# A change to a kernel

A Trainium2 kernel in raw Bass. Each change is traced through the code before it is run; then its result is given, and at the end why.

## The inputs

From the reference program:

~~~python
kernel_name = 'mk_perceiver_d4_seqx_r8_7ef273'
~~~

The reference program's inputs, by name, type and shape:

~~~text
x: float32 [64, 32, 128]
ctx_1024: float32 [64, 257, 128]
L0_xattn_W1: float32 [128, 128]
L0_xattn_b1: float32 [128]
L0_xattn_W2: float32 [128, 128]
L0_xattn_b2: float32 [128]
L0_xattn_gamma: float32 [128]
L0_xattn_beta: float32 [128]
L0_attn_A_log: float32 [128, 16]
L0_attn_D_param: float32 [128]
L0_attn_W_delta: float32 [128, 128]
L0_attn_b_delta: float32 [128]
L0_attn_W_B: float32 [128, 16]
L0_attn_W_C: float32 [128, 16]
L0_attn_W_router: float32 [128, 4]
L0_attn_Wg: float32 [4, 128, 256]
L0_attn_Wu: float32 [4, 128, 256]
L0_attn_Wd: float32 [4, 256, 128]
L0_attn_wn_exp: float32 [4, 256]
L0_attn_norm_w: float32 [128]
L0_ffn_router_w: float32 [128, 4]
L0_ffn_router_b: float32 [4]
L0_ffn_wq: float32 [4, 128, 128]
L0_ffn_bq: float32 [4, 128]
L0_ffn_wk: float32 [4, 128, 128]
L0_ffn_bk: float32 [4, 128]
L0_ffn_wv: float32 [4, 128, 128]
L0_ffn_bv: float32 [4, 128]
L0_ffn_wo: float32 [4, 128, 128]
L0_ffn_bo: float32 [4, 128]
L1_xattn_edge_index: int32 [2, 16]
L1_xattn_Wq: float32 [128, 128]
L1_xattn_bq: float32 [128]
L1_xattn_Wk: float32 [128, 128]
L1_xattn_bk: float32 [128]
L1_xattn_Wv: float32 [128, 128]
L1_xattn_bv: float32 [128]
L1_attn_w_q: float32 [128, 128]
L1_attn_w_k: float32 [128, 128]
L1_attn_w_v: float32 [128, 128]
L1_attn_w_o: float32 [128, 128]
L1_ffn_w12: float32 [8, 256, 128]
L1_ffn_w3: float32 [8, 128, 128]
L1_ffn_shared_w1: float32 [512, 128]
L1_ffn_shared_w2: float32 [512, 128]
L1_ffn_shared_w3: float32 [128, 512]
L1_ffn_router_w: float32 [8, 128]
L1_ffn_expert_bias: float32 [8]
L2_xattn_hW: float32 [128, 128]
L2_xattn_hb: float32 [128]
L2_xattn_cW: float32 [128, 128]
L2_xattn_cb: float32 [128]
L2_xattn_qW: float32 [128, 128]
L2_xattn_qb: float32 [128]
L2_xattn_kW: float32 [128, 128]
L2_xattn_kb: float32 [128]
L2_xattn_vW: float32 [128, 128]
L2_xattn_vb: float32 [128]
L2_xattn_oW: float32 [128, 128]
L2_xattn_ob: float32 [128]
L2_attn_wq: float32 [128, 128]
L2_attn_bq: float32 [128]
L2_attn_wk: float32 [128, 128]
L2_attn_bk: float32 [128]
L2_attn_wv: float32 [128, 128]
L2_attn_bv: float32 [128]
L2_attn_wo: float32 [128, 128]
L2_attn_bo: float32 [128]
L2_ffn_gate_w: float32 [16, 128]
L2_ffn_w1: float32 [16, 128, 512]
L2_ffn_w2: float32 [16, 512, 128]
L3_xattn_ln1_g: float32 [128]
L3_xattn_ln1_b: float32 [128]
L3_xattn_ln2_g: float32 [128]
L3_xattn_ln2_b: float32 [128]
L3_xattn_Wq: float32 [128, 1024]
L3_xattn_Wkv: float32 [128, 2048]
L3_xattn_Wo: float32 [1024, 128]
L3_attn_w_qkvw: float32 [128, 512]
L3_attn_w_out: float32 [128, 128]
L3_ffn_ln1_g: float32 [128]
L3_ffn_ln1_b: float32 [128]
L3_ffn_ln2_g: float32 [128]
L3_ffn_ln2_b: float32 [128]
L3_ffn_Wq: float32 [128, 128]
L3_ffn_Wk: float32 [128, 128]
L3_ffn_Wv: float32 [128, 128]
L3_ffn_Wo: float32 [128, 128]
L3_ffn_Wg: float32 [128, 8]
L3_ffn_W1: float32 [8, 128, 512]
L3_ffn_b1: float32 [8, 512]
L3_ffn_W2: float32 [8, 512, 128]
L3_ffn_b2: float32 [8, 128]
~~~

## The kernel

This version passes the check below. Parts that the changes do not touch are left out, as marked.

~~~python
from contextlib import ExitStack
import numpy as np
import concourse.bass as bass
from concourse import mybir
F32 = mybir.dt.float32
BF16 = mybir.dt.bfloat16
I32 = mybir.dt.int32
ALU = mybir.AluOpType
ACT = mybir.ActivationFunctionType
AXX = mybir.AxisListType.X
P = 128
NB, S, D = 64, 32, 128
NTOK = NB * S
NT = NTOK // P
BT = P // S
NQ = 4
QW = NTOK // NQ
# ... lines 18 to 62 left out
    def done(self, name, key, by=1):
        t, sem = self.tally, f"{self.engine}_{work_of(name)}"
        self.count[sem] = self.count.get(sem, 0) + by
        assert not t.dry or (name, key) not in t.at, (name, key)
        t.at[name, key] = sem, self.count[sem]
        return t.sem(sem), by
# ... lines 69 to 71 left out
    def prev(self):
        return f"{self.engine}_step", self.n
    def due(self, *events):
        out = {}
        for event in events:
            if event is None:
                continue
            name, key = event
            if any(isinstance(k, int) and k < 0 for k in (key if isinstance(key, tuple) else (key,))):
                continue
            sem, value = ("any", 1) if self.tally.dry else self.tally.at[event]
            if value > max(self.seen.get(sem, 0), out.get(sem, 0)):
                out[sem] = value
        if self.tally.dry:
            return []
        self.seen.update(out)
        return [(self.tally.sem(sem), value) for sem, value in out.items()]
class Region:
    def __init__(self, arena, lo, hi):
        self.arena, self.lo, self.at, self.hi = arena, lo, lo, hi
    def take(self, *shape, parts=P):
        n = int(np.prod(shape))
# ... lines 94 to 122 left out
CONST_PACK = [("ident", P), ("ones", P), ("upto", P), ("block", P), ("headmask", HG), ("rowmask", BT),
              ("causal", S), ("ramp", S), ("rowid", S), ("slotbase", 16), ("minus_half", 1), ("select", 32), ("headsum", S),
              ("eps_root", 1), ("answer", 2 * NT), ("region", 8), ("number", 40)]
# ... lines 126 to 137 left out
def quarter(ap, q):
    return ap[:, 4 * q:4 * q + 4, :]
# ... lines 140 to 143 left out
def cut(q):
    return slice(QW * q, QW * q + QW)
class Ground:
    def __init__(self, nc, stack, t):
# ... lines 148 to 152 left out
        self.XT = keep.take(NTOK)
# ... lines 154 to 175 left out
def norm_stats_dve(e, T, tag, q, src, eps, small, ready=None, twice=False, by_act=False, key=None):
# ... lines 177 to 204 left out
def norm_apply_dve(e, T, tag, q, dst, src, small, gamma=None, beta=None, twice=False, key=None):
# ... lines 206 to 228 left out
def norm_dve(e, T, tag, dst, src, eps, small, ready=None, gamma=None, beta=None, twice=False):
# ... lines 230 to 241 left out
def norm_pool(e, T, g, tag, small, twice=False, qs=range(NQ)):
# ... lines 243 to 246 left out
    norm_pool(e, T, g, tag, small, qs=(q,))
# ... lines 248 to 272 left out
def cols_pe(e, T, g, tag, src, free, banks, ready=None, warm=(0, 0, 0, 0), qs=range(NQ)):
# ... lines 274 to 291 left out
def cols_act(e, T, g, tag, dst, banks, by_position=False, qs=range(0, NQ, 2)):
# ... lines 293 to 297 left out
def cols_dve(e, T, g, tag, dst, banks, by_position=False, qs=range(1, NQ, 2)):
# ... lines 299 to 303 left out
def lin_pe(e, T, g, tag, w_, src, free, banks, ready, qs=range(NQ)):
# ... lines 305 to 311 left out
def lin_act(e, T, g, tag, dst, banks, bias=None, qs=range(0, NQ, 2)):
# ... lines 313 to 321 left out
def lin_dve(e, T, g, tag, dst, banks, bias=None, qs=range(1, NQ, 2)):
# ... lines 323 to 331 left out
def rows_pe(e, T, g, tag, src, w_, q, b, free, ready, after):
# ... lines 333 to 335 left out
    for j in range(4):
        at = QW * q + P * j
# ... lines 338 to 406 left out
def rows_to_x_dve(e, T, g, tag, b, q, bias=None, tmp=None):
# ... lines 408 to 428 left out
        norm_pool(e, T, self.g, self.n, self.g.small, qs=(q,))
    def start_dve(self, e, T, by_position=False):
# ... lines 431 to 437 left out
    def start_pe(self, e, T, free, fill=None):
# ... lines 439 to 443 left out
        cols_pe(e, T, g, self.n, g.XN, free, range(4), warm=warm, qs=range(NQ - 1))
        if fill is not None:
            fill()
        cols_pe(e, T, g, self.n, g.XN, free, range(4), warm=warm, qs=(NQ - 1,))
    def start_act(self, e, T, by_position=False):
# ... lines 449 to 500 left out
    def pe(self, e, T, free, ready, more, steps, idle, first=None):
# ... lines 502 to 566 left out
    def act(self, e, T, more, steps, first=None):
# ... lines 568 to 639 left out
class L0Cross(Layer):
    n, STEPS, COLS = 0, NT + 9, (3, 4, 6, 7)
    STATS_AT, ROOT_AT, ROWS_AT = {19: (0,), 21: (1, 2), 24: (3,)}, {20: (0,), 21: (1, 2)}, {21: (0,), 23: (1, 2)}
    def __init__(self, g):
# ... lines 644 to 646 left out
        self.x = CrossAttention(g, 0, room, g.XT, 1.0 / float(np.sqrt(np.float32(D) + np.float32(1e-8))), self.O, NT, turned=True)
        self.tmp, self.small2 = room.take(NT, D), room.take(NT, 8)
        self.oT, self.hT = room.take(NTOK), room.take(NTOK)
# ... lines 650 to 690 left out
        cols_act(e, T, g, 0, g.XT, self.COLS, qs=(0,))
# ... lines 692 to 774 left out
class L0Attn(Layer):
# ... lines 776 to 778 left out
    def __init__(self, g):
# ... lines 780 to 782 left out
        self.delta, self.dab, self.negA = room.take(NTOK), room.take(NTOK), room.take(SN)
        self.parts = room.take(NTOK // 2).bitcast(BF16)
        self.select = room.take(SN).bitcast(BF16)
        self.rest = [room.take(QW) for _ in range(2)]
        self.Ar, self.Ur = room.take(RING, QW), room.take(RING, QW)
# ... lines 788 to 794 left out
        self.sg, self.gT, self.sq = ([room.take(2, QW) for _ in range(2)] for _ in range(3))
        self.wd = room.take(E * 2, D)
        self.squares = self.delta.rearrange("p (t d) -> p t d", d=D)
        assert S * 10.0 * np.sqrt(D) < 1.0e4
# ... lines 799 to 818 left out
    def pe(self, e, T):
# ... lines 820 to 872 left out
        for i in range(self.STEPS):
# ... lines 874 to 894 left out
            if q is not None:
                for w in T.due(free[self.DB]):
                    e.wait_ge(*w)
                for k in range(4):
                    at = QW * q + P * k
# ... lines 900 to 1265 left out
    def pe(self, e, T, free, fill=None):
# ... lines 1267 to 1316 left out
    def dve(self, e, T, fill=None):
# ... lines 1318 to 1368 left out
    def act(self, e, T, fill=None):
# ... lines 1370 to 1406 left out
class HeadStream:
# ... lines 1408 to 1423 left out
    def done(self, m):
        x, i = divmod(m - 6, NT)
        return (x, i // 4) if i % 4 == 0 and 0 <= x < len(self.parts) else None
    def pe(self, e, T, free, more):
# ... lines 1428 to 1472 left out
        def back(m):
# ... lines 1474 to 1476 left out
        for m in range(self.N + 3):
            if m < self.N:
                scores(m)
            if 0 <= m - 3 < self.N:
                back(m - 3)
# ... lines 1482 to 1566 left out
    def pool(self, e, T, more, first=None, then=None):
# ... lines 1568 to 1593 left out
class L0Ffn(Layer):
    n, E, unread = 2, 4, 8
    def __init__(self, g):
# ... lines 1597 to 1599 left out
        self.qT, self.OT = [g.XN.rearrange("p t d -> p (t d)"), room.take(NTOK)], room.take(NTOK)
        self.kT = [room.take(NTOK) for _ in range(2)]
# ... lines 1602 to 1748 left out
class L1Cross(Layer):
    n, STEPS = 3, NT + 4
    def __init__(self, g):
        self.g = g
        room = g.room(3)
        self.qT, self.kqT, self.qb = room.take(NTOK), room.take(NTOK), room.take(NT)
# ... lines 1755 to 1812 left out
class L2Cross(Layer):
    n, STEPS, unread = 6, NT + 6, 3
    def __init__(self, g):
        self.g = g
        room = g.room(6)
        self.hT, self.qT, self.cqT = room.take(NTOK), room.take(NTOK), room.take(NTOK)
        self.qb, self.kc = room.take(NT), room.take(1)
        self.O = g.XN
        self.scale = float(1.0 / np.sqrt(np.float32(D)))
# ... lines 1822 to 1924 left out
class GatedExperts:
    def __init__(self, g, tag, room, experts, n_hidden, down, gate):
        self.g, self.tag, self.n_hidden, self.down, self.gate = g, tag, n_hidden, down, gate
        self.places = [(x, q) for x in experts for q in range(NQ)]
        self.hT = [room.take(n_hidden, QW) for _ in range(2)]
# ... lines 1930 to 1957 left out
class L1Attn(Layer):
    n = 4
    KINDS = ("k", "q")
    def __init__(self, g):
        self.g = g
        room = g.room(4)
        self.dst = [room.take(NTOK), room.take(NTOK)]
        self.rows, self.ms = [room.take(NT, D) for _ in range(2)], [room.take(NT, H) for _ in range(2)]
        self.squares = [room.take(4 * H, HD) for _ in range(2)]
        self.OT = room.take(NTOK)
        self.heads = HeadStream(g, 4, room, [(self.dst[1], self.dst[0], lambda q: [cols("a1_q", q)], lambda q: [cols("a1_k", q)],
                                              g.W["a1_wvT"], None)], g.XT, float(1.0 / np.sqrt(np.float32(HD))), self.OT,
# ... lines 1970 to 2059 left out
class L1Ffn(Layer):
    n, E, HS = 5, 8, 512
    def __init__(self, g):
# ... lines 2063 to 2068 left out
        self.sg = [room.take(QW) for _ in range(3)]
# ... lines 2070 to 2091 left out
        before = None
# ... lines 2093 to 2157 left out
        before = None
# ... lines 2159 to 2177 left out
class L2Attn(Layer):
    n = 7
    KEEP = min(S, max(1, int(np.log(S))))
    def __init__(self, g):
# ... lines 2182 to 2184 left out
        self.qT, self.kT, self.OT = room.take(NTOK), room.take(NTOK), room.take(NTOK)
        self.heads = HeadAttention(g, 7, room, self.qT, self.kT, lambda q: [lin("a2_q", q), lin("a2_k", q)], g.XT, W["a2_wvT"],
                                   float(np.float32(1.0) / np.sqrt(np.float32(HD))), self.OT, bias_row=W["a2_bv"], keepall=True)
# ... lines 2188 to 2200 left out
        for b, src, ready, name, after in ((0, h.mx.rearrange("p t h -> p (t h)"), ("h_less", (7, NT - 1)), "a2_best_turned", "a2_best"),
                                           (1, self.sel.rearrange("p a s -> p (a s)"), ("a2_sel", 0), "a2_sel_turned", "a2_chosen")):
# ... lines 2203 to 2267 left out
class L2Ffn(Layer):
    n, E, F = 8, 16, 512
    CAP = int(1.25 * NTOK / 16)
# ... lines 2271 to 2273 left out
    def __init__(self, g):
# ... lines 2275 to 2278 left out
        self.back, self.slot, self.gate = room.take(NT, D), room.take(NT).bitcast(I32), room.take(NT)
# ... lines 2280 to 2288 left out
        self.before = [room.take(NT, E), room.take(NT, E)]
        self.beforeh = room.take(NT * E // 2).bitcast(BF16)
        self.slotf = room.take(NT)
        self.rows = room.take(self.NST, D)
# ... lines 2293 to 2363 left out
        self.after.free = free
# ... lines 2365 to 2383 left out
    def pool(self, e, T):
        g, t = self.g, self.g.t
        self.start_pool(e, T)
        e.memset(self.back, 0.0).then_inc(*T.done("f2_cleared", 0))
# ... lines 2388 to 2397 left out
        for i in range(NT):
            e.indirect_dma_start(self.back[:, i, :], None, t["slots_out"][:, :],
# ... lines 2400 to 2406 left out
    def dve_add(self, e, T, t):
# ... lines 2408 to 2410 left out
        e.scalar_tensor_tensor(out=g.X[:, t, :], in0=self.back[:, t, :], scalar=self.gate[:, t:t + 1], in1=g.X[:, t, :],
# ... lines 2412 to 2427 left out
        before, other = self.before
# ... lines 2429 to 2483 left out
class L3Cross(Layer):
# ... lines 2485 to 2538 left out
    def answer(self, n):
# ... lines 2540 to 2691 left out
    def pe(self, e, T):
# ... lines 2693 to 2750 left out
        def thirds(m):
            for w in T.due(("k3_p3", m), self.latents_in(m)):
                e.wait_ge(*w)
            for h in range(2):
# ... lines 2755 to 2757 left out
                free[6 + h] = self.answer(2 * m + h)
        def project(i):
            for w in T.due(free[5], self.answer(BT * i + 2), self.answer(BT * i + 3), ("x3_folded", 7)):
# ... lines 2761 to 2977 left out
class L3Attn(Layer):
# ... lines 2979 to 2991 left out
    def __init__(self, g):
# ... lines 2993 to 3013 left out
        self.yT = [room.take(QW) for _ in range(NQ)]
        self.back = [g.XT[:, cut(q)].rearrange("p (c d) -> p c d", c=4) for q in range(NQ)]
# ... lines 3016 to 3055 left out
    def store(self, e, T, q, half=None):
# ... lines 3057 to 3069 left out
    def fetch(self, e, T, q, half=None):
        for w in T.due((f"m3_back{q}", (half, "out", 3, 1))):
            e.wait_ge(*w)
        for c in range(4):
            e.dma_start(self.back[q][:, c, :], self.g.t["mixed"][c][self.BG * q:self.BG * q + self.BG].rearrange(
# ... lines 3075 to 3104 left out
    def pe(self, e, T):
# ... lines 3106 to 3108 left out
        def turn_back(q, b):
            for w in T.due(free[b], (f"m3_back{q}", 3)):
                e.wait_ge(*w)
            for c in range(4):
                m = e.transpose(PS[:, b, P * c:P * c + P], self.back[q][:, c, :], g.C["ident"])
# ... lines 3114 to 3407 left out
class L3Ffn(Layer):
    n, ends, E, F, K = 11, 12, 8, 512, 2
    ROW = D + 2
    TILES = (2 * NTOK - E) // P + E
# ... lines 3412 to 3415 left out
    def __init__(self, g):
# ... lines 3417 to 3419 left out
        self.small, self.hr = early.take(NT, 8), early.take(NT, D)
        room = Region(g.arena, g.MID_LO, ARENA - self.EARLY)
        self.qT, self.kT, self.OT = room.take(NTOK), room.take(NTOK), room.take(NTOK)
        self.heads = HeadStream(g, 11, room, [(self.qT, self.kT, lambda q: [lin("f3_q", q)], lambda q: [lin("f3_k", q)], W["f3_Wv"], None)],
                                g.XT, float(1.0 / np.sqrt(np.float32(HD))), self.OT)
        self.fill = room.take(NT, self.ROW)
        self.rows = [room.take(NT, self.ROW) for _ in range(2)]
        self.logits, self.probs = room.take(NT, E), room.take(NT, E)
        self.sel, self.key = [room.take(NT, E) for _ in range(2)], room.take(4, E)
        self.both = room.take(NT * E // 2).bitcast(BF16).rearrange("p (t e) -> p t e", e=E)
        self.run, self.runh = room.take(NT + 1, E), room.take(NT * E // 2).bitcast(BF16).rearrange("p (t e) -> p t e", e=E)
        self.upto, self.ones = room.take(P // 2).bitcast(BF16), room.take(P // 2).bitcast(BF16)
        self.top, self.first, self.place = [room.take(4) for _ in range(2)], room.take(4), room.take(4, E)
        self.ex, self.den, self.slotf = room.take(NT), room.take(4), room.take(4)
        self.slot = [room.take(NT).bitcast(I32) for _ in range(2)]
        self.count, self.tiles, self.end, self.skip = (room.take(1, parts=E) for _ in range(4))
        self.full, self.past = room.take(NT, parts=E), room.take(self.TILES, parts=E)
        self.listf, self.list = room.take(self.TILES, parts=1), room.take(self.TILES, parts=1).bitcast(I32)
        self.w = [room.take(self.WIDTH) for _ in range(self.RING)]
        self.x = [room.take(self.ROW) for _ in range(self.SLOTS)]
        self.xT, self.hT, self.y = [room.take(P) for _ in range(2)], [room.take(4, P) for _ in range(3)], [room.take(D) for _ in range(4)]
        self.wT = room.take(NTOK, parts=E)
        self.back = [ap.rearrange("p (t d) -> p t d", d=D) for ap in (self.qT, self.kT)]
    def begin_dve(self, e, T, q):
        norm_stats_dve(e, T, "f3_h", 0, self.g.X[:, q::NQ, :], 1e-5, self.small[:, q::NQ, :], twice=True, key=q)
    def begin_pool(self, e, T, q):
        root_pool(e, T, self.g, self.small[:, q::NQ, 0:2], ("f3_h", q), ("norm_var", ("f3_h", q)))
    def begin_rows_dve(self, e, T, q):
        W = self.g.W
        norm_apply_dve(e, T, "f3_h", 0, self.hr[:, q::NQ, :], self.g.X[:, q::NQ, :], self.small[:, q::NQ, :], W["f3_g1"], W["f3_b1"],
                       twice=True, key=q)
    def once(self, e, T, quarters):
        for q in quarters:
            for t in range(4 * q, 4 * q + 4):
                i = e.tensor_scalar(self.g.XN[:, t, :], self.g.X[:, t, :], self.small[:, t, 6:7], self.small[:, t, 0:1],
                                    ALU.subtract, ALU.mult)
            i.then_inc(*T.done("normed", (11, q)))
    def half(self, e, T):
        fence_before(e, T, self.n + 1)
    def since(self, m, n):
        x = self.heads.done(m - n)
        return x[1] if x is not None and x[1] < NQ - 1 else None
    def normed(self, q):
        return "normed", ("f3_m", q)
    def loaded(self, k):
        return f"f3_tile{k % self.SLOTS}", k
    def weighed(self, k):
        return f"f3_weights{k % self.RING}", k
    def sp(self, e, T):
        g, t, E = self.g, self.g.t, self.E
        lists = t["lists"].rearrange("(a p) w -> a p w", p=P)
        fence_before(e, T, self.n)
        for w in T.due(("f3_zero", 0)):
            e.wait_ge(*w)
        for x in range(E):
            e.dma_start(t["lists"][NTOK * x:NTOK * x + NTOK, :].rearrange("(p a) w -> p a w", p=P),
                        self.fill).then_inc(*T.done("f3_slots_in", x, 16))
        e.dma_start(lists[NT * E], self.fill[:, 0, :]).then_inc(*T.done("f3_slots_in", E, 16))
        def weights(k):
            for w in T.due(("f3_down", k - self.RING)):
                e.wait_ge(*w)
            at = e.value_load(self.list[0:1, k:k + 1], min_val=0, max_val=NT * E)
            x = g.nc.s_assert_within(at >> 4, 0, E)
            e.dma_start(self.w[k % self.RING], t["f3_w"][bass.DynSlice(x, 1)].rearrange("a p f -> (a p) f")).then_inc(
                *T.done(*self.weighed(k), 16))
            return at
        def rows(k, at):
            j = k - self.SLOTS
            for w in T.due(("f3_rows_out", j), (f"f3_gathered{j % 4}", j)):
                e.wait_ge(*w)
            e.dma_start(self.x[k % self.SLOTS], lists[bass.DynSlice(at, 1)].rearrange("a p w -> (a p) w")).then_inc(*T.done(*self.loaded(k), 16))
        for w in T.due(("f3_list", 0)):
            e.wait_ge(*w)
        at = [weights(k) for k in range(self.LEAD)]
        for w in T.due(("f3_scattered", 2 * NT - 1)):
            e.wait_ge(*w)
        for k in range(self.LEAD):
            rows(k, at[k])
        for k in range(self.LEAD, self.TILES):
            rows(k, weights(k))
# ... lines 3500 to 3509 stand in the diff
                e.wait_ge(*w)
            e.dma_start(out[QW * q:QW * q + QW, :].rearrange("(a p) d -> p a d", p=P), quarter(g.X, q)).then_inc(*T.done("out", q, 16))
    def pe(self, e, T):
        g, W, E, C, free = self.g, self.g.W, self.E, self.g.C, dict.fromkeys(range(8))
        fence_before(e, T, self.n)
        cols_pe(e, T, g, "f3_h", self.hr, free, range(4), lambda q: [("normed", ("f3_h", x)) for x in range(NQ)], warm=(2, 0, 0, 0))
        lin_pe(e, T, g, "f3_q", W["f3_Wq"], g.XT, free, range(4, 8), lambda q: [cols("f3_h", q)])
        lin_pe(e, T, g, "f3_k", W["f3_Wk"], g.XT, free, range(4), lambda q: [cols("f3_h", q)])
        def turn_rows(q):
            cols_pe(e, T, g, "f3_m", self.rows[0][:, :, 0:D], free, (self.BANKS[q][0],), qs=(q,))
            free[self.BANKS[q][0]] = ("cols_act", ("f3_m", q))
        def route(q):
            rows_pe(e, T, g, "f3_r", g.XT, W["f3_Wg"], q, self.BANKS[q][1], free, [("cols_act", ("f3_m", q))], ("f3_logit", q))
        def locate(q):
            at, b = slice(4 * q, 4 * q + 4), self.BANKS[q][2]
            for w in T.due(free[b], ("f3_counts", q)):
                e.wait_ge(*w)
            e.matmul(g.PS[:, b, 0:4 * E], self.upto, self.both[:, at], start=True, stop=False)
            e.matmul(g.PS[:, b, 0:4 * E], self.ones, self.runh[:, at], start=False, stop=True).then_inc(*T.done("f3_located", q))
            free[b] = ("f3_place", q)
        def more(m):
            if self.heads.done(m) is not None:
                q = self.heads.done(m)[1]
                rows_pe(e, T, g, "f3_o", self.OT, W["f3_Wo"], q, self.heads.BANK, free, [self.heads.output(0, q)],
                        ("f3_second", q))
            if self.since(m, 2) is not None:
                turn_rows(self.since(m, 2))
            if self.since(m, 3) is not None:
                route(self.since(m, 3))
            if self.since(m, 5) in range(2):
                locate(self.since(m, 5))
        self.heads.pe(e, T, free, more)
        e.drain().then_inc(*T.done("left_pe", self.n))
        free = dict.fromkeys(range(8))
        self.half(e, T)
        locate(2)
        turn_rows(3)
        route(3)
        locate(3)
        for name, out, left, right, before in (("count", g.PS[0:E, 4, 0:1], self.run[:, NT, :], C["ones"][:, 0:1], ("f3_counts", NQ - 1)),
                                               ("end", g.PS[0:E, 4, 0:1], C["upto"][0:E, 0:E], self.tiles, ("f3_tiles", 0)),
                                               ("list", g.PS[0:1, 4, 0:self.TILES], self.skip, self.past, ("f3_past", 0))):
            for w in T.due(free[4], before):
                e.wait_ge(*w)
            e.matmul(out, left, right, start=True, stop=True).then_inc(*T.done("f3_located", name))
            free[4] = (f"f3_{name}", 0)
        for q in range(NQ):
            for w in T.due(free[4 + q], ("f3_gates", q)):
                e.wait_ge(*w)
            for j in range(4):
                k = e.transpose(g.PS[0:E, 4 + q, P * j:P * j + P], self.probs[:, 4 * q + j, :], C["ident"])
            k.then_inc(*T.done("f3_gates_turned", q))
            free[4 + q] = ("f3_wT", q)
        for q in range(NQ):
            rows_pe(e, T, g, "f3_b", self.wT, W["f3_bo"][0:E, :], q, q, free, [("f3_wT", q)], ("rows_read", ("f3_b", q)))
        def turn(k):
            b = k % 2
            for w in T.due(free[b], self.loaded(k)):
                e.wait_ge(*w)
            e.transpose(g.PS[:, b, 0:P], self.x[k % self.SLOTS][:, 0:D], C["ident"]).then_inc(*T.done("f3_turned", k))
            free[b] = ("f3_sT_dve", k)
        def hidden(k):
            b = 2 + k % 2
            for w in T.due(free[b], self.weighed(k), ("f3_sT_dve", k)):
                e.wait_ge(*w)
            for f in range(4):
                i = e.matmul(g.PS[:, b, P * f:P * f + P], self.w[k % self.RING][:, P * f:P * f + P], self.xT[k % 2], start=True, stop=True)
            i.then_inc(*T.done("f3_hidden", k))
            free[b] = ("f3_gelu", k)
        def down(k):
            b, w2 = 4 + k % 2, self.w[k % self.RING][:, self.F:self.F + 4 * D]
            for w in T.due(free[b], ("f3_gelu", k)):
                e.wait_ge(*w)
            for f in range(4):
                i = e.matmul(g.PS[:, b, 0:D], self.hT[k % 3][:, f, :], w2[:, D * f:D * f + D], start=f == 0, stop=f == 3)
            i.then_inc(*T.done("f3_down", k))
            free[b] = ("f3_rows_out", k)
        idle_pe(e, T, g, free, 6, 2)
        turn(0)
        for k in range(self.TILES + 2):
# ... lines 3590 to 3632 left out
    def pool(self, e, T):
# ... lines 3634 to 3640 left out
        for c in range(self.K):
            i = e.tensor_copy(self.rows[c][:, :, D + 1].bitcast(I32), g.C["answer"][:, NT * c:NT * c + NT])
        i.then_inc(*T.done("f3_select", 0))
        def scatter(q, tiles):
            for w in T.due(("f3_slot", q), ("f3_parts", q), self.normed(q), ("f3_slots_in", self.E), ("f3_select", 0)):
                e.wait_ge(*w)
            for i in tiles:
                for c in range(self.K):
                    at = self.slot[c].bitcast(mybir.dt.uint32)[:, i:i + 1]
                    e.indirect_dma_start(t["lists"][:, :], bass.IndirectOffsetOnAxis(ap=at, axis=0), self.rows[c][:, i, :], None,
                                         bounds_check=NTOK * self.E - 1, oob_is_err=False).then_inc(*T.done("f3_scattered", 2 * i + c, 16))
# ... lines 3652 to 3664 left out
        for k in range(self.TILES):
# ... lines 3666 to 3668 left out
            e.indirect_dma_start(t["answers"][:, :], bass.IndirectOffsetOnAxis(ap=at, axis=0), self.y[k % 4], None,
                                 bounds_check=2 * NTOK - 1, oob_is_err=False).then_inc(*T.done(f"f3_gathered{k % 4}", k, 16))
    def pick(self, e, T, q):
# ... lines 3672 to 3678 left out
        for c in range(self.K):
# ... lines 3680 to 3708 left out
    def spot(self, e, T, q):
# ... lines 3710 to 3714 left out
        for c in range(self.K):
# ... lines 3716 to 3729 left out
        g1, g2 = (self.rows[c][:, at, D] for c in range(self.K))
# ... lines 3731 to 3751 left out
        for w in T.due(("f3_end", 0)):
            e.wait_ge(*w)
        e.tensor_scalar(self.past, g.C["number"][0:E, 0:self.TILES], self.end, None, ALU.is_ge).then_inc(*T.done("f3_past", 0))
        for w in T.due(("f3_located", "list")):
            e.wait_ge(*w)
        e.tensor_tensor(self.listf, g.PS[0:1, 4, 0:self.TILES], g.C["number"][0:1, 0:self.TILES], ALU.add).then_inc(*T.step())
        for w in T.due(T.prev()):
            e.wait_ge(*w)
        e.tensor_scalar(self.list, self.listf, float(NT * E), None, ALU.min).then_inc(*T.done("f3_list", 0))
    def gates(self, e, T, q):
        g, wide, x = self.g, [P, 4, self.E], quarter(self.g.X, q)
        g1, g2 = (self.rows[c][:, 4 * q:4 * q + 4, D] for c in range(self.K))
        p, a, b = quarter(self.probs, q), quarter(self.sel[0], q), quarter(self.sel[1], q)
        e.tensor_tensor(a, a, spread(g1, wide, 2), ALU.mult).then_inc(*T.step())
        e.tensor_tensor(b, b, spread(g2, wide, 2), ALU.mult).then_inc(*T.step())
        for w in T.due(T.prev()):
            e.wait_ge(*w)
        e.tensor_tensor(p, a, b, ALU.add).then_inc(*T.done("f3_gates", q))
        e.tensor_tensor(x, x, quarter(g.XN, q), ALU.add).then_inc(*T.step())
    def dve(self, e, T):
        g, W = self.g, self.g.W
        fence_before(e, T, self.n)
        self.begin_rows_dve(e, T, NQ - 1)
        self.once(e, T, range(2))
        cols_dve(e, T, g, "f3_h", g.XT, range(4))
        self.once(e, T, range(2, NQ))
        lin_dve(e, T, g, "f3_q", self.qT, range(4, 8))
        lin_dve(e, T, g, "f3_k", self.kT, range(4))
        e.memset(self.run[:, 0, :], 0.0).then_inc(*T.step())
        e.tensor_copy(self.upto, g.C["upto"])
        e.tensor_copy(self.ones, g.C["ones"])
        def stats(q):
            norm_stats_dve(e, T, "f3_m", q, g.XN, 1e-5, self.small)
        def rows(q):
            norm_apply_dve(e, T, "f3_m", q, self.rows[0][:, :, 0:D], g.XN, self.small, W["f3_g2"], W["f3_b2"])
        def more(m):
            if self.heads.done(m) is not None:
                q = self.heads.done(m)[1]
                x = quarter(g.XN, q)
                for w in T.due(("rows_out", ("f3_o", q))):
                    e.wait_ge(*w)
                e.tensor_tensor(x, four(g.PS[:, self.heads.BANK, :]), x, ALU.add).then_inc(*T.done("f3_second", q))
                for w in T.due(("f3_second", q)):
                    e.wait_ge(*w)
                stats(q)
            if self.since(m, 1) is not None:
                rows(self.since(m, 1))
            if self.since(m, 3) is not None:
                self.pick(e, T, self.since(m, 3))
            if self.since(m, 5) in range(2):
                self.spot(e, T, self.since(m, 5))
        self.heads.dve(e, T, more)
        e.drain().then_inc(*T.done("left_dve", self.n))
        self.half(e, T)
        rows(3)
        self.spot(e, T, 2)
        self.pick(e, T, 3)
        self.spot(e, T, 3)
        self.tile_list(e, T)
        for q in range(NQ):
            self.gates(e, T, q)
        for q in range(NQ):
            x = quarter(g.X, q)
            for w in T.due(("rows_out", ("f3_b", q)), T.prev()):
                e.wait_ge(*w)
            e.tensor_tensor(x, four(g.PS[:, q, :]), x, ALU.add).then_inc(*T.done("rows_read", ("f3_b", q)))
        def turned(k):
            for w in T.due(("f3_turned", k), ("f3_hidden", k - 2)):
                e.wait_ge(*w)
            e.tensor_copy(self.xT[k % 2], g.PS[:, k % 2, 0:P]).then_inc(*T.done("f3_sT_dve", k))
        turned(0)
        for k in range(self.TILES + 2):
            if k + 1 < self.TILES:
                turned(k + 1)
            if k >= 2:
                j = k - 2
                for w in T.due(("f3_down", j), (f"f3_gathered{j % 4}", j - 4)):
                    e.wait_ge(*w)
                e.tensor_scalar(self.y[j % 4], g.PS[:, 4 + j % 2, 0:D], self.x[j % self.SLOTS][:, D:D + 1], None,
                                ALU.mult).then_inc(*T.done("f3_rows_out", j))
# ... lines 3832 to 3838 stand in the diff
def weights_in(n):
    return [("in_weights", "mid")] * (3 <= n) + [("in_weights", "late")] * (9 <= n)
def tensor_program(e, T, layers):
    for x in layers:
        for w in T.due(*weights_in(x.n)):
            e.wait_ge(*w)
        x.pe(e, T)
        e.drain().then_inc(*T.done("left_pe", x.ends))
def vector_program(e, T, layers):
    for x in layers:
        for w in T.due(*weights_in(x.n)):
            e.wait_ge(*w)
        x.dve(e, T)
        e.drain().then_inc(*T.done("left_dve", x.ends))
def scalar_program(e, T, layers):
    for x in layers:
        for w in T.due(*weights_in(x.n)):
            e.wait_ge(*w)
        x.act(e, T)
        e.drain().then_inc(*T.done("left_act", x.ends))
def pool_program(e, T, layers):
    for x in layers:
        for w in T.due(*weights_in(x.n)):
            e.wait_ge(*w)
        x.pool(e, T)
        e.drain().then_inc(*T.done("left_pool", x.ends))
def sync_program(e, T, layers, g):
    t = g.t
    for x in layers:
        if x.n == 2:
            fence_before(e, T, 2)
            e.dma_start(g.mid_words, t["mid"]).then_inc(*T.done("in_weights", "mid", 16))
        if x.n == 4:
            fence_before(e, T, 4)
            e.dma_start(g.late_words, t["late"]).then_inc(*T.done("in_weights", "late", 16))
        x.sp(e, T)
    for w in T.due(*((f"left_{x}", layers[-1].ends) for x in ("pe", "dve", "act", "pool"))):
        e.wait_ge(*w)
    for w in T.due(*(("out", q) for q in range(NQ)), *((f"in_x{q}", 0) for q in range(NQ)), ("in_const", 0), ("in_weights", "first"), ("in_weights", "mid"), ("in_weights", "late"),
                   ("f2_slots_in", "zero"), ("f2_slots_in", "rows"), *((f"f2_gathered{q}", 4 * q + 3) for q in range(NQ)), ("f2_scattered", NT - 1),
                   *((f"x3_v3{q}", (q, 1)) for q in range(NQ)), ("x3_last_in", 0), *((f"m3_back{c}", 0) for c in range(4))):
        e.wait_ge(*w)
def program(nc, t, out):
    with ExitStack() as stack:
        g = Ground(nc, stack, t)
        layers = [x(g) for x in LAYERS]
        layers[11].out = out
        layers[10].after = layers[11]
        layers[8].after, layers[9].before, layers[9].inner = layers[9], layers[8], layers[10]
        layers[10].around = layers[9]
        for x in range(7):
            layers[x].follower, layers[x + 1].begun = layers[x + 1], True
        tally = Tally(nc, stack)
        dry = Dry()
        tensor_program(dry, View(tally, "pe"), layers)
        vector_program(dry, View(tally, "dve"), layers)
        scalar_program(dry, View(tally, "act"), layers)
        pool_program(dry, View(tally, "pool"), layers)
        sync_program(dry, View(tally, "sp"), layers, g)
        tally.dry = False
        block = stack.enter_context(nc.Block())
        @block.tensor
        def _(e):
            tensor_program(e, View(tally, "pe"), layers)
        @block.vector
        def _(e):
            vector_program(e, View(tally, "dve"), layers)
        @block.scalar
        def _(e):
            scalar_program(e, View(tally, "act"), layers)
        @block.gpsimd
        def _(e):
            pool_program(e, View(tally, "pool"), layers)
        @block.sync
        def _(e):
            sync_program(e, View(tally, "sp"), layers, g)
def constants():
    p = np.arange(P)
    rows = {
        "ident": np.eye(P),
        "ones": np.ones((P, P)),
        "upto": p[:, None] <= p[None, :],
        "block": p[:, None] // S == p[None, :] // S,
        "headmask": (p[:, None] // HD) % HG == np.arange(HG),
        "rowmask": p[:, None] // S == np.arange(BT),
        "causal": p[:, None] % S <= np.arange(S)[None, :],
        "ramp": np.broadcast_to(S - np.arange(S), (P, S)),
# ... lines 3926 to 3932 stand in the diff
        "slotbase": np.broadcast_to(np.arange(16) * int(1.25 * NTOK / 16), (P, 16)),
    }
    return np.concatenate([np.asarray(rows[n], np.float32) for n, _ in CONST_PACK], axis=1)
def kernel(**inputs):
    import concourse.bacc as bacc
    from concourse.bass_utils import run_bass_kernel_spmd
    a = {k: np.asarray(v) for k, v in inputs.items()}
    def col(v):
        return v.reshape(P, 1)
    def row(v):
        return np.broadcast_to(v.reshape(1, -1), (P, v.size))
    def stacked(w):
        return w.transpose(1, 0, 2).reshape(P, -1)
    def deep(w):
        return w.reshape(w.shape[0], -1, P, w.shape[-1]).transpose(2, 0, 1, 3).reshape(P, -1)
    def pad(w):
        return np.concatenate([w, np.zeros((P - w.shape[0],) + w.shape[1:], w.dtype)], axis=0)
    def pad8(w):
        return np.concatenate([w, np.zeros((1,) + w.shape[1:], w.dtype)], axis=0)
    Wkv = a["L3_xattn_Wkv"]
    def heads_T(w):
        return w.reshape(P, 16, 64).transpose(2, 1, 0).reshape(64, -1)
    parts = {
        "x0_W1": a["L0_xattn_W1"], "x0_W2": a["L0_xattn_W2"], "x0_b1": col(a["L0_xattn_b1"]),
        "x0_b2": row(a["L0_xattn_b2"]), "x0_gamma": row(a["L0_xattn_gamma"]), "x0_beta": row(a["L0_xattn_beta"]),
        "a0_A": a["L0_attn_A_log"], "a0_D": col(a["L0_attn_D_param"]), "a0_Wdelta": a["L0_attn_W_delta"],
        "a0_bdelta": col(a["L0_attn_b_delta"]),
        "a0_WBC": np.concatenate([a["L0_attn_W_B"], a["L0_attn_W_C"]] * 3, axis=1),
        "a0_Wr": a["L0_attn_W_router"], "a0_Wg": stacked(a["L0_attn_Wg"]), "a0_Wu": stacked(a["L0_attn_Wu"]),
        "a0_Wd": deep(a["L0_attn_Wd"]), "a0_wn": a["L0_attn_wn_exp"].reshape(8, P).T,
        "a0_normw": row(a["L0_attn_norm_w"]),
        "f0_rw": a["L0_ffn_router_w"], "f0_rb": row(a["L0_ffn_router_b"]), "f0_wq": stacked(a["L0_ffn_wq"]),
        "f0_wk": stacked(a["L0_ffn_wk"]), "f0_wv": stacked(a["L0_ffn_wv"]), "f0_wo": stacked(a["L0_ffn_wo"]),
        "f0_bq": a["L0_ffn_bq"].T, "f0_bk": a["L0_ffn_bk"].T, "f0_bv": a["L0_ffn_bv"].T, "f0_bo": row(a["L0_ffn_bo"]),
        "x1_WqT": a["L1_xattn_Wq"].T, "x1_Wk": a["L1_xattn_Wk"], "x1_WvT": a["L1_xattn_Wv"].T,
        "x1_bq": col(a["L1_xattn_bq"]), "x1_bk": col(a["L1_xattn_bk"]), "x1_bv": row(a["L1_xattn_bv"]),
        "a1_wqT": a["L1_attn_w_q"].T, "a1_wkT": a["L1_attn_w_k"].T, "a1_wvT": a["L1_attn_w_v"].T,
        "a1_woT": a["L1_attn_w_o"].T,
        "f1_w12T": a["L1_ffn_w12"].transpose(2, 0, 1).reshape(P, -1),
        "f1_w3T": a["L1_ffn_w3"].transpose(2, 0, 1).reshape(P, -1),
        "f1_s1T": a["L1_ffn_shared_w1"].T, "f1_s2T": a["L1_ffn_shared_w2"].T,
        "f1_s3T": deep(a["L1_ffn_shared_w3"].T[None]), "f1_rwT": a["L1_ffn_router_w"].T,
        "f1_eb": row(a["L1_ffn_expert_bias"]),
        "x2_hWT": a["L2_xattn_hW"].T, "x2_cW": a["L2_xattn_cW"], "x2_cWT": a["L2_xattn_cW"].T,
        "x2_qWT": a["L2_xattn_qW"].T, "x2_kW": a["L2_xattn_kW"], "x2_kWT": a["L2_xattn_kW"].T,
        "x2_vWT": a["L2_xattn_vW"].T, "x2_oWT": a["L2_xattn_oW"].T, "x2_hb": col(a["L2_xattn_hb"]),
        "x2_cb": col(a["L2_xattn_cb"]), "x2_qb": col(a["L2_xattn_qb"]), "x2_kb": col(a["L2_xattn_kb"]),
        "x2_vb": col(a["L2_xattn_vb"]), "x2_ob": row(a["L2_xattn_ob"]),
        "a2_wqT": a["L2_attn_wq"].T, "a2_wkT": a["L2_attn_wk"].T, "a2_wvT": a["L2_attn_wv"].T,
        "a2_woT": a["L2_attn_wo"].T, "a2_bq": col(a["L2_attn_bq"]), "a2_bk": col(a["L2_attn_bk"]),
        "a2_bv": row(a["L2_attn_bv"]), "a2_bo": row(a["L2_attn_bo"]), "f2_gwT": a["L2_ffn_gate_w"].T,
        "x3_g1": row(a["L3_xattn_ln1_g"]), "x3_b1": row(a["L3_xattn_ln1_b"]), "x3_g2": row(a["L3_xattn_ln2_g"]),
        "x3_b2": row(a["L3_xattn_ln2_b"]),
        "x3_left": np.concatenate([heads_T(a["L3_xattn_Wq"]), heads_T(Wkv[:, 1024:2048])], axis=0),
        "x3_right": np.concatenate([heads_T(Wkv[:, 0:1024]),
                                    a["L3_xattn_Wo"].reshape(16, 64, D).transpose(1, 0, 2).reshape(64, -1)], axis=0),
        "a3_w": a["L3_attn_w_qkvw"], "a3_wo": a["L3_attn_w_out"],
        "f3_g1": row(a["L3_ffn_ln1_g"]), "f3_b1": row(a["L3_ffn_ln1_b"]), "f3_g2": row(a["L3_ffn_ln2_g"]),
        "f3_b2": row(a["L3_ffn_ln2_b"]),
        "f3_Wq": a["L3_ffn_Wq"], "f3_Wk": a["L3_ffn_Wk"], "f3_Wv": a["L3_ffn_Wv"], "f3_Wo": a["L3_ffn_Wo"],
        "f3_Wg": a["L3_ffn_Wg"], "f3_bo": pad(a["L3_ffn_b2"]),
    }
    ctx = a["ctx_1024"]
    rows = ctx[:, 0:UA].reshape(NT, BT, 2, P, D)
    keys = ctx.reshape(NT, BT, U, D).transpose(0, 3, 1, 2)
    arrays = {
        "x": a["x"].reshape(NTOK, D),
        "const": constants(),
        "w0": np.concatenate([parts[n] for n, _ in L0_PACK], axis=1),
        "mid": np.concatenate([parts[n] for n, _ in MID_PACK], axis=1),
        "late": np.concatenate([parts[n] for n, _ in LATE_PACK], axis=1),
        "ctx": np.concatenate([keys[:, :, 0:2].reshape(NT, P, -1), keys[:, :, 2:, UA], rows.transpose(0, 3, 1, 2, 4).reshape(NT, P, -1),
                               np.repeat(ctx[:, UA], S, axis=0).reshape(NT, P, D), keys[:, :, 2:].reshape(NT, P, -1)], axis=2),
        "ctx_last": ctx[:, UA],
        "f3_w": pad8(np.concatenate([a["L3_ffn_W1"], a["L3_ffn_W2"].reshape(8, 4, P, D).transpose(0, 2, 1, 3).reshape(8, P, -1),
                                     a["L3_ffn_b1"].reshape(8, 4, P).transpose(0, 2, 1)], axis=2)),
        "f2_w1": a["L2_ffn_w1"],
        "f2_w2": a["L2_ffn_w2"].reshape(16, 4, P, D).transpose(0, 2, 1, 3).reshape(16, P, -1),
    }
    arrays = {k: np.ascontiguousarray(v) for k, v in arrays.items()}
    nc = bacc.Bacc("TRN2", target_bir_lowering=False, num_devices=1)
    t = {k: nc.dram_tensor(f"in_{k}", v.shape, F32, kind="ExternalInput").ap() for k, v in arrays.items()}
    nslot = 16 * int(1.25 * NTOK / 16)
    for name, shape in (("slots_in", (nslot, D)), ("slots_out", (nslot, D)), ("lat_rows", (NTOK, D)),
                        ("last_rows", (NB, D)), ("mixed", (4, NB, S * S)),
                        ("lists", (8 * NTOK + P, D + 2)), ("answers", (2 * NTOK, D))):
# ... lines 4019 to 4023 left out
~~~

## The check

Each version is built for the chip and then run in the instruction-level simulator with its race detector on. The run must end, and the outputs must be finite and agree with the reference within bounds. A version can fail by a data race, a semaphore race, a deadlock, NaN or inf, wrong values, a read of memory that it has not written, or a refusal by the build. The simulator fills memory that was never written with NaN and refuses most reads of bytes that still belong to an earlier tile.

## Change 1, to the kernel above

~~~diff
--- before.py
+++ after.py
@@ -3500,10 +3500,10 @@
         for k in range(self.TILES - 4, self.TILES):
             for w in T.due((f"f3_gathered{k % 4}", k)):
                 e.wait_ge(*w)
+        rows = t["answers"].rearrange("(c p a) d -> c p a d", c=self.K, a=NT)
         for q in range(NQ):
             for c in range(self.K):
-                e.dma_start(quarter(self.back[c], q), t["answers"][NTOK * c + QW * q:NTOK * c + QW * q + QW, :].rearrange(
-                    "(a p) d -> p a d", p=P)).then_inc(*T.done(f"f3_back{q}", (q, c), 16))
+                e.dma_start(quarter(self.back[c], q), rows[c, :, 4 * q:4 * q + 4, :]).then_inc(*T.done(f"f3_back{q}", (q, c), 16))
         out = self.out.rearrange("b s d -> (b s) d")
         for q in range(NQ):
             for w in T.due(("f3_final", q)):
@@ -3832,7 +3832,7 @@
         for q in range(NQ):
             x = quarter(g.X, q)
             for c in range(self.K):
-                for w in T.due((f"f3_back{q}", (q, 1)), T.prev()):
+                for w in T.due((f"f3_back{q}", (q, c)), T.prev()):
                     e.wait_ge(*w)
                 e.tensor_tensor(x, x, quarter(self.back[c], q), ALU.add).then_inc(*(T.done("f3_final", q) if c else T.step()))
 LAYERS = (L0Cross, L0Attn, L0Ffn, L1Cross, L1Attn, L1Ffn, L2Cross, L2Attn, L2Ffn, L3Cross, L3Attn, L3Ffn)
@@ -3926,7 +3926,7 @@
         "rowid": p[:, None] % S == np.arange(S),
         "headsum": p[:, None] // S == np.arange(S)[None, :] // HD,
         "minus_half": np.full((P, 1), -0.5),
-        "answer": np.arange(2 * NT)[None, :] * P + np.arange(P)[:, None],
+        "answer": np.arange(2 * NT)[None, :] // NT * NTOK + np.arange(P)[:, None] * NT + np.arange(2 * NT)[None, :] % NT,
         "region": np.broadcast_to(np.arange(8) * NTOK, (P, 8)), "number": np.broadcast_to(np.arange(40), (P, 40)),
         "eps_root": np.full((P, 1), 1.1920929e-07),
         "select": (p[:, None] % 32 == np.arange(32)) & (p[:, None] < 96),
~~~

### Trace

1. Hunks in order.
 - `sp`, line 3500: a new local `rows`, a four-axis view of DRAM `answers` (4096 x 128). The eight loads into `self.back[c]` read `rows[c, :, 4 * q:4 * q + 4, :]`; names `f3_back{q}` and keys `(q, c)` are unchanged.
 - `dve`, line 3832: the wait key goes from `(q, 1)` to `(q, c)`.
 - `constants`, line 3926: the `"answer"` values are permuted, with the same shape of 128 x 32.

2. Name check. `def rows(k, at)` is already local to `sp`. Does the rebinding break its calls? The last call is `rows(k, weights(k))` in the loop up to `self.TILES`, which ends before the new assignment. Each `sp` call makes its own locals, so the dry pass and the real pass both run `def rows` again. It closes there.

3. The view. With c=2 and a=16, p = 4096/32 = 128. Row index = 2048c + 16p + a. For q=0, c=0, p=0 the rows are 0..3; for q=2, c=1, p=5 they are 2048+80+8..11 = 2136..2139; for q=3, c=1, p=127 they are 4092..4095, the last row exactly. The destination `quarter(self.back[c], q)` is [128, 4, 128], the same shape. Partitions come from dim 0 on the SBUF side, and the last dim is contiguous.

4. The constant. Column j, partition p holds (j//16)*2048 + 16p + j%16. For j=0, p=127 it is 2032; j=17, p=0 gives 2049; j=31, p=127 gives 4095. The pool program copies `g.C["answer"][:, NT * c:NT * c + NT]` into column D+1 of `self.rows[c]`, so token (p, t) of choice c is addressed to row 2048c + 16p + t. Step 3 reads exactly that row for partition p, tile t. Values stay unique and below the bound `2 * NTOK - 1` = 4095, and are exact in fp32. Any reader of this constant in omitted lines cannot be checked; the printed use agrees with the view.

5. Are the answers landed before the loads? `sp` still waits `f3_gathered{k % 4}` for the last four k. Each earlier scatter on the same name is awaited by `turned`'s loop through `("f3_gathered{j % 4}", j - 4)` before `self.y[j % 4]` is rewritten, so at most one scatter per name is in flight. The new read of `answers` is ordered.

6. The moved wait. `done` does `self.count[sem] = self.count.get(sem, 0) + by`, and the semaphore is chosen from `work_of(name)`, with no key in it. Both loads of a quarter use the name `f3_back{q}`, so both raise one semaphore. If nothing earlier counted there, q=0, c=0 records 16 and c=1 records 32. Whatever `work_of` strips, the two keys share a semaphore, 16 apart.

7. Does anything hold the second load until the first lands? The loop body is `e.dma_start(...)` for c=0, then at once for c=1, with no `wait_ge` between. Both are in flight together. The Vector program used to ask for (q, 1), the full 32, which only both complete loads can supply. Now for c=0 it asks for 16.

8. Run on q=0. Load c=0 can have raised the count by 10 while c=1 has raised it by 6: the wait at 16 is met, and `tensor_tensor(x, x, quarter(self.back[0], 0), ALU.add)` reads bytes that six engines of load c=0 may still owe. The Trainium skill, on DMA semaphores, states this case: with two DMAs in flight on one semaphore, the later one's early completions can fill the count of the earlier. It also says completion is not FIFO per issuing engine, so the shared sync queue does not rescue the order.

9. Middle and last trips: q=2 and q=3 have the same pair and the same half-count wait. For c=1 the wait at the full count is sound. Does `T.prev()` cover c=0? It names the Vector engine's own previous step, not a DMA, so it does not order the load. The running sum itself stays ordered: c=1 waits for the c=0 add through `T.prev()`.

10. Weighing. The permutation and the view agree, shapes are legal, and nothing points to a refusal by the build or a cycle. The fault is the intermediate count: a wait at the first load's value that increments of either load can meet. It exists at every q and does not depend on timing luck to be present in the program. An unordered read of `back[0]` follows from it, but the ambiguous wait comes first. The forecast is that the race detector reports a semaphore race on `f3_back{q}`.

Verdict before the run: it fails with a semaphore race (chance of passing: 5 in 100).

### Result

The version failed with a semaphore race.

~~~text
SemaphoreRace: DVE (I-20986) waits for semaphore $239 s_sp_back0 >= 224, which can be met by SP (I-28714) (incremented it to 224) and also by SP (I-28715) (incremented it to 240): on hardware the wait may pass after either.
~~~

## Trying a fix

Steps 6 to 8 found it: for q=0, `s_sp_back0 >= 224` is the wait for key `(0, 0)`, and 240 belongs to `(0, 1)`. A repair must hold the second load until the first lands; this keeps the per-load wait and needs no new semaphore.

~~~diff
--- before.py
+++ after.py
@@ -3502,6 +3502,9 @@
                 e.wait_ge(*w)
         rows = t["answers"].rearrange("(c p a) d -> c p a d", c=self.K, a=NT)
-        for q in range(NQ):
-            for c in range(self.K):
+        for c in range(self.K):
+            for q in range(NQ):
+                if c:
+                    for w in T.due((f"f3_back{q}", (q, c - 1))):
+                        e.wait_ge(*w)
                 e.dma_start(quarter(self.back[c], q), rows[c, :, 4 * q:4 * q + 4, :]).then_inc(*T.done(f"f3_back{q}", (q, c), 16))
         out = self.out.rearrange("b s d -> (b s) d")
~~~

With c outermost, each quarter's first load is issued before any second load, and `sp` waits for `(q, 0)` before issuing `(q, 1)`. Increments toward 240 are then ordered after those that make 224, so both waits name one load each. The counts per semaphore stay the same. The sync queue waits only for its own earlier loads, so no cycle arises. The remaining risk is a left-out reader of `"answer"` that the permutation breaks, which seems small. Chance of passing: 92 in 100.

The patched version passed the check.

The patched version passed the check in the simulator; it was not run on a chip. The patch cures the fault and keeps the view, the permutation and the `(q, c)` wait. It gives up the overlap of a quarter's two loads. The cause's "A repair must hold the second load" is too strong: a separate semaphore for each load would also do.

## Why change 1 failed

The rule that decides the case is the message's: while two loads that share a semaphore are in flight together, an intermediate count does not show which of them has landed. The Trainium skill's DMA page gives the same arithmetic. Before the change, both adds of a quarter waited for `(q, 1)`, a count that needs every increment of both loads.

A chip could be harmed too: the skill page reports stale reads on trn2 when two DMAs in flight share a semaphore. This kernel was not run on a chip.

The trace in hindsight. The forecast was right, by the real cause; steps 6 to 8 decided it. Step 7 gives wrong values: for q=0 "the full 32" is 240 and "it asks for 16" is 224, because 208 had been counted there before; step 6 had made its 16 and 32 conditional, and the gap of 16 holds. Step 8 repeats "the wait at 16 is met"; the wait is at 224. Step 4 says values are "below the bound"; the largest, 4095, equals `2 * NTOK - 1`. Step 4's doubt over omitted readers of `"answer"` is settled for the simulator by the patched version, which keeps the permutation.

To carry over. When a wait is for one of several DMAs that share a semaphore, check whether another DMA that may be in flight can supply part of that count. If it can, wait for the count that needs all of those in flight, order the later increments after the counted ones or after the wait, or give each DMA its own semaphore.
